# A change to a kernel

A Trainium2 kernel in raw Bass. Each change is traced through the code before it is run; then its result is given, and at the end why.

## The inputs

The reference program's inputs, by name, type and shape:

~~~text
x: float32 [4, 1024, 512]
ctx_768: float32 [4, 1024, 384]
L0_xattn_Wq: float32 [512, 1024]
L0_xattn_Wk: float32 [384, 1024]
L0_xattn_Wv: float32 [384, 1024]
L0_xattn_Wo: float32 [1024, 512]
L0_xattn_bo: float32 [512]
L0_xattn_gamma: float32 [512]
L0_xattn_beta: float32 [512]
L1_xattn_norm_w: float32 [512]
L1_xattn_wq: float32 [512, 512]
L1_xattn_wkv: float32 [384, 1024]
L1_xattn_wout: float32 [512, 512]
~~~

## The kernel

This version passes the check below. Parts that the changes do not touch are left out, as marked.

~~~python
from contextlib import ExitStack
import numpy as np
import concourse.bass as bass
from concourse import mybir
F32 = mybir.dt.float32
F32R = mybir.dt.float32r
F16 = mybir.dt.float16
ALU = mybir.AluOpType
ACT = mybir.ActivationFunctionType
AX = mybir.AxisListType
B, S, D, DC = 4, 1024, 512, 384
P = 128
TT = S // P
HALF = 512
HT = HALF // P
XC, CC = D // P, DC // P
HEADS = 16
D0, D1 = 64, D // HEADS
G0, G1 = P // D0, P // D1
TURNS0, TURNS1 = HEADS // G0, HEADS // G1
KT = S // P
LN_EPS = RMS_EPS = 1e-5
L2_EPS = 1e-12
QK_SCALE = 64.0
RING = 8
BANKS = 3
C_RING = 2
TURN = [(b, l, p) for b in range(B) for l in (0, 1) for p in range((TURNS0, TURNS1)[l])]
N_TURNS = len(TURN)
HEADS_OF = [(G0, G1)[l] for _, l, _ in TURN]
WIDTH_OF = [(D0, D1)[l] for _, l, _ in TURN]
UNITS_OF = [g // 2 for g in HEADS_OF]
ORDER = ((0, 0), (0, 1), (1, 0), (1, 1), (2, 0), (2, 1), (3, 0), (3, 1), (4, 0), (4, 1), (5, 0), (5, 1),
         (6, 0), (7, 0), (6, 1), (7, 1), (8, 0), (9, 0), (8, 1), (9, 1), (10, 0), (10, 1), (11, 0), (11, 1))
HALVES = [(b * (TURNS0 + TURNS1) + t, n) for b in range(B) for t, n in ORDER]
HALF_NO = {half: i + 1 for i, half in enumerate(HALVES)}
def first_turn(b, l):
    return TURN.index((b, l, 0))
class Entry:
    def __init__(self, kind, t, i=0):
        self.kind, self.t, self.i = kind, t, i
        self.full = self.act = self.dve = self.high = self.rope = None
        self.banks, self.before = (), ()
        self.cols, self.led = P, False
WORK = ("R", "T", "q", "k", "v", "kr", "qr", "kT", "qT", "den", "den_end", "out", "ct", "xt")
ACT_FREES = ("T", "v", "den", "ct", "xt")
HIGHS = ("q", "k", "kT", "qT")
def E(kind, t, *which):
    return [Entry(kind, t, i) for i in (which or (0,))]
def lead(kind, t, i):
    return [Entry("lead", t, (kind, i))]
def rowmaxes(t, half):
    return [Entry("R", t, (half, n, qt)) for n in range(2) for qt in range(HT)]
def transposed(l, b, half, *cs):
    return [Entry("xt", (b, l), (c, half)) for c in cs]
def context(b, *ts):
    s = []
    for t in ts:
        s += E("ct", b, t)
        if b > 0 and t + C_RING < TT:
            s += E("load_c", b, t + C_RING)
    return s
class Step:
    def __init__(self, t=None, n=None, kts=(), late=False):
        self.t, self.n, self.kts, self.late = t, n, kts, late
        self.first, self.early, self.fill, self.rest = [], [], [], []
def layer0_beside(b, p, n, t):
    nx, ah = t + 1, t + 2
    if p < 6:
        if n == 0:
            return [E("T", t, 1) + (E("k", nx, 1) if p == 0 and b > 0 else []), E("q", nx, 1), E("v", nx, 0), E("v", nx, 1)]
        return [E("T", nx, 0), E("q", ah, 0), E("k", ah, 0), E("k", ah, 1)]
    t6, t7, t8, t9 = (b * (TURNS0 + TURNS1) + i for i in (6, 7, 8, 9))
    return {(6, 0): [E("T", t6, 1), E("q", t7, 1), E("v", t7, 0) + E("T", t7, 0), E("v", t7, 1)],
            (7, 0): [[], E("kr", t8, 0), E("kr", t8, 1), []],
            (6, 1): [E("T", t7, 1), [], [], E("kT", t8, 0, 1) + E("norm_a", (b, 1), 0) + E("kr", t9, 0)],
            (7, 1): [E("norm_b", (b, 1), 0) + lead("v", t8, 0) + transposed(1, b, 0, 0, 1, 2, 3) + E("v", t8, 0) + E("qr", t8, 0),
                     E("v", t8, 1) + E("kr", t9, 1), E("qT", t8, 0), []]}[p, n]
# ... lines 79 to 94 left out
    if b < B - 1:
        nb = b + 1
        more = {(1, 0): ((1, E("load_x", nb, 0, 1) + E("load_c", nb, *range(C_RING))),),
                (1, 1): ((5, E("norm_a", (nb, 0), 0)), (6, E("norm_b", (nb, 0), 0))),
                (2, 1): ((0, E("norm_a", (nb, 0), 1)), (1, context(nb, 0, 1)), (2, context(nb, 2, 3) + transposed(0, nb, 0, 0, 1)),
                         (2, E("norm_b", (nb, 0), 1)), (3, context(nb, 4, 5) + transposed(0, nb, 0, 2, 3)), (4, context(nb, 6, 7)),
                         (5, transposed(0, nb, 1, 0, 1)), (6, transposed(0, nb, 1, 2, 3)), (7, lead("k", t12, 0))),
                (3, 0): ((0, E("k", t12, 0)), (1, E("k", t12, 1)), (2, lead("q", t12, 0)), (3, E("q", t12, 0)), (4, lead("q", t12, 1)),
                         (5, E("q", t12, 1))),
                (3, 1): ((0, lead("v", t12, 0)), (1, E("v", t12, 0)), (2, lead("v", t12, 1)), (3, E("v", t12, 1)), (4, E("T", t12, 0)),
                         (7, E("k", t13, 0) + E("q", t13, 0))),
                }.get((p, n), ())
    for at, entries in more:
        s[at] += entries
    return s
def maxima_beside(t, n):
    b, l, p = TURN[t]
    if l == 1:
        if p < TURNS1 - 1 or b == B - 1:
            return [[]] * 8
        r = rowmaxes(t + 1, 0) + rowmaxes(t + 1, 1)
        ends = (0, 0, 0, 0, 0, 0, 0, 2, 4, 6, 8, 10, 12, 14, 16, 16, 16)
        return [r[ends[8 * n + i]:ends[8 * n + i + 1]] for i in range(8)]
    if p > 5 and n == 1:
        return [[]] * 4
    if (p, n) == (5, 1):
        r = rowmaxes(t + 1, 1) + rowmaxes(t + 2, 0)[:1]
        ends = (0, 2, 5, 7, 9)
    elif (p, n) == (6, 0):
        r = rowmaxes(t + 1, 0)[1:]
        ends = (0, 2, 5, 7, 7)
    else:
        r = rowmaxes(t, 1) if p == 7 else rowmaxes(t + 1, n)
        ends = (0, 2, 4, 6, 8)
    return [r[ends[i]:ends[i + 1]] for i in range(4)]
def add_results(half, t, n, beside, maxima):
    b, l, p = TURN[t]
    outs = [Entry("out", t, n * HT + i) for i in range(HT)]
    if len(half) == 8:
        at = 0 if maxima[0] else len(beside[0])
        beside[0][at:at] = E("den", t, n)
        half[2].early += E("recip", t, n)
        half[4].early += E("norm_o", t, n)
        each = 2 if (l, p) == (0, TURNS0 - 1) else 1
        for i in range(HT // each):
            beside[4 + i][:0] = outs[i * each:(i + 1) * each]
        if (l, p) == (1, TURNS1 - 1) and n == 0 and b < B - 1:
            beside[7] += E("swap", b + 1, 0)
        return
    beside[0][:0] = E("den", t, n)
    half[1].early += E("recip", t, n)
    half[2].early += E("norm_o", t, n)
    if l == 1:
        beside[2][:0] = outs[0:2]
        beside[3][:0] = outs[2:4] + E("swap", b + 1, 1)
    elif (p, n) == (7, 0):
        beside[2][:0] = outs[0:2]
        beside[3][:0] = outs[2:4]
    else:
        beside[2][:0] = outs[0:1]
        beside[3][:0] = outs[1:2]
def make_plan():
    first = Step()
# ... lines 158 to 169 left out
    for j, (t, n) in enumerate(HALVES):
        b, l, p = TURN[t]
        n_steps = 8 if l else 4
        beside = layer1_beside(b, p, n) if l else layer0_beside(b, p, n, t)
        maxima = maxima_beside(t, n)
        per = KT // n_steps
        half = [Step(t, n, tuple(range(i * per, i * per + per))) for i in range(n_steps)]
        if j > 0:
            add_results(half, *HALVES[j - 1], beside, maxima)
        if j > 1 and TURN[HALVES[j - 1][0]][1] == 0:
            t0, n0 = HALVES[j - 2]
            if TURN[t0][1] == 0 and (TURN[t0][2], n0) != (7, 0):
                for i in range(2):
                    beside[i] = E("out", t0, n0 * HT + 2 + i) + beside[i]
        if (l, p, n) in ((0, 5, 1), (0, 6, 0)):
            beside[2] += beside[1][:1]
            beside[1] = maxima[1][1:2] + beside[1][1:]
            maxima[1] = maxima[1][::2]
        if (l, p, n) == (0, 6, 0):
            beside[2] = maxima[2][1:] + beside[2][1:] + beside[2][:1]
            maxima[2] = maxima[2][:1]
        for i, st in enumerate(half):
            at = 1 if len(maxima[i]) == 1 and not (l == 1 or (p, n) == (7, 1)) else len(maxima[i]) - 1
            st.first, st.rest = maxima[i][:at], maxima[i][at:]
            st.fill = beside[i]
        steps += half
    end = Step()
    t = N_TURNS - 1
    end.fill = E("den_end", t, 1) + E("norm_o", t, 1) + E("out", t, 4, 5, 6, 7)
    steps.append(end)
    for kinds, load in ((("q", "qr"), "load_q"), (("k", "kr"), "load_k"), (("v",), "load_v"), (("out",), "load_o")):
        for t in range(N_TURNS - 2):
            st = [st for st in steps if any(e.kind in kinds and e.t == t for e in st.fill)][-1]
            at = [n for n, e in enumerate(st.fill) if e.kind in kinds and e.t == t][-1]
            st.fill.insert(at + 1, Entry(load, t + 2))
    return steps
PLAN = make_plan()
def in_order(st):
    return st.first + st.early + st.fill + st.rest
def on_vector(st):
    at = max([n for n, e in enumerate(st.fill) if e.kind in WORK], default=0)
    if st.rest and st.fill and st.fill[at].kind in HIGHS:
        return st.first + st.early, st.fill[:at] + st.rest + st.fill[at:]
    return st.first + st.early, st.fill + st.rest
def number():
    items = {(e.kind, e.t, e.i): e for st in PLAN for e in in_order(st)}
    last = [None] * (BANKS + 4)
    n = {"full": 0, "act": 0, "dve": 0, "high": 0, "rope": 0}
    for st in PLAN:
        lasts = [e for e in st.fill if e.kind in WORK + ("lead",) and e.kind != "R"][-1:]
        for e in in_order(st):
            at_end = e in lasts
            if st.t is not None:
                e.cols = WIDTH_OF[st.t]
            led = e.kind == "lead"
            if led:
                e = items[e.i[0], e.t, e.i[1]]
                e.led = True
            if e.kind not in WORK:
                continue
            if e.led and not led:
                pass
            elif e.kind == "R":
                e.banks = e.banks or (0, 1)
            else:
                free = range(BANKS)
                if st.rest:
                    free = (2,) if at_end else (0, 1)
                free = [b for b in free if last[b] is None or last[b].full is not None]
                e.banks = (min(free, key=lambda b: (last[b].full if last[b] else 0, b)),)
            if led or not e.led:
# ... lines 241 to 256 left out
        for part in on_vector(st):
            for e in part:
                if e.kind in WORK and e.kind not in ACT_FREES:
                    n["dve"] += 1
                    e.dve = n["dve"]
    return items
ITEM = number()
UNIT = [(t, n, kt, u) for t, n in HALVES for kt in range(KT) for u in range(UNITS_OF[t])]
UNIT_NO = {unit: i for i, unit in enumerate(UNIT)}
ADD_NO = {}
# ... lines 267 to 269 left out
def half_no(t, n):
    return HALF_NO[t, n]
def buffer_of(t, n):
    return HALF_NO[t, n] % 2
def block_no(t, n, kt):
    return (half_no(t, n) - 1) * KT + kt + 1
def adds_after(t, n, kt, u):
    return ADD_NO[t, n, max(kt, 1), u]
def turn0_no(t):
    b, _, p = TURN[t]
    return b * TURNS0 + p
def norm_no(which, half):
    b, l = which
    return 4 * b + 2 * l + half + 1
def build(nc, rows, x, ctx_in, wq0, wk0, wv0, wo0, bo, gamma, beta, norm_w, wq1, wkv1, wout1,
          cos_t, sin_t, ident_t, out):
    kv1 = wkv1.rearrange("(c p) n -> p c n", p=P)
    WEIGHTS = ({"q": wq0.rearrange("(c p) n -> p c n", p=P), "k": wk0.rearrange("(c p) n -> p c n", p=P),
                "v": wv0.rearrange("(c p) n -> p c n", p=P), "o": wo0},
               {"q": wq1.rearrange("(c p) n -> p c n", p=P), "k": kv1[:, :, 0:D], "v": kv1[:, :, D:2 * D],
                "o": wout1})
    x_rows = x.rearrange("b (t p) d -> b p t d", p=P)
    c_rows = ctx_in.rearrange("b (t p) d -> b p t d", p=P)
    out_rows = out.rearrange("b (t p) d -> b p t d", p=P)
    def tokens(half):
        return slice(half * HALF, (half + 1) * HALF)
    def tile(t):
        return slice(t * P, (t + 1) * P)
    def tiles_of(half):
        return slice(half * HT, (half + 1) * HT)
    with ExitStack() as ctx:
        def sb(name, shape, dt=F32, scope=ctx):
            return scope.enter_context(nc.sbuf_tensor(name, shape, dt))
        def sem(name):
            return ctx.enter_context(nc.semaphore(name))
        ident = sb("ident", [P, P])
        ones_r = sb("ones_r", [P, P], F32R)
        ones = [sb("ones_scaled", [P, D0]), sb("ones_plain", [P, D1])]
        cos = sb("cos", [P, TT, D1])
        sin = sb("sin", [P, TT, D1])
        affine = sb("affine", [P, 3, XC])
        bo_all = sb("bo_all", [P, D])
        power = sb("power", [P, HT * G1])
        gate = sb("gate", [P, 2])
        stats = sb("stats", [P, TT, 6])
        mv = sb("mv", [P, TT, 2])
# ... lines 316 to 321 left out
        hT = sb("hT", [P, XC, S])
        cT = sb("cT", [P, CC, S])
        wq = [sb(f"wq{i}", [P, XC, P]) for i in range(2)]
        wk = [sb(f"wk{i}", [P, CC, P]) for i in range(2)]
        wv = [sb(f"wv{i}", [P, CC, P]) for i in range(2)]
        wo = [sb(f"wo{i}", [P, D]) for i in range(2)]
        v_tok = [sb(f"v_tok{i}", [P, KT, P]) for i in range(2)]
        probs = sb("probs", [P, RING, 2, HALF])
        acc = [sb(f"acc{n}", [P, G1, HALF]) for n in range(2)]
        o_sum = [sb(f"o_sum{n}", [P, HALF]) for n in range(2)]
        sums = sb("sums", [P, HALF])
        recip = sb("recip", [P, HALF])
        den_t = sb("den_t", [P, G1, HT])
        recip_t = sb("recip_t", [P, G1, HT])
        tile_max = sb("tile_max", [P, HT, G0, 2])
        neg_max = sb("neg_max", [P, HT, P])
        shift = [sb(f"shift{i}", [P, S], F32R) for i in range(2)]
        raw = [sb(f"raw_{n}", [P, TT, G1, D1]) for n in ("k", "q")]
        turned = [sb(f"turned{i}", [P, HT, G1, D1]) for i in range(2)]
        squares = [sb(f"squares{i}", [P, HT * G1, D1]) for i in range(2)]
        sumsq = [sb(f"sumsq{i}", [P, HT * G1]) for i in range(2)]
        inv = [sb(f"inv{i}", [P, HT * G1]) for i in range(2)]
        high, low = {}, {}
        for i in range(2):
            with ExitStack() as scope:
                for n in ("k", "q"):
                    high[0, n, i] = sb(f"{n}_high{i}", [P, S], F32R, scope)
                    low[0, n, i] = sb(f"{n}_low{i}", [P, S], F32R, scope)
            with ExitStack() as scope:
                for n in ("k", "q"):
                    high[1, n, i] = sb(f"{n}1_high{i}", [P, S], F16, scope)
                    low[1, n, i] = sb(f"{n}1_low{i}", [P, S], F16, scope)
            room = sb(f"operands{i}", [P, 4, S])
        scores = ctx.enter_context(nc.psum_tensor("scores", [P, 4, HALF], F32))
        o_acc = ctx.enter_context(nc.psum_tensor("o_acc", [P, HALF], F32))
        work = ctx.enter_context(nc.psum_tensor("work", [P, BANKS, HALF], F32))
# ... lines 358 to 366 left out
        resid_in = [sem(f"resid_in{i}") for i in range(2)]
        stored = [sem(f"stored{i}") for i in range(2)]
        w_in = {(n, i): sem(f"w{n}_in{i}") for n in ("q", "k", "v", "o") for i in range(2)}
        bias_ok = sem("bias_ok")
        bn_ok = sem("bn_ok")
        aggr_ok = sem("aggr_ok")
        mean_sq_step = sem("mean_sq_step")
        var_ok = sem("var_ok")
        rstd_ok = sem("rstd_ok")
        xn_ok = sem("xn_ok")
        work_full = sem("work_full")
        act_freed = sem("act_freed")
        dve_freed = sem("dve_freed")
        high_ok = sem("high_ok")
        neg_max_ok = sem("neg_max_ok")
        scores_ok = sem("scores_ok")
        exp_ok = sem("exp_ok")
        add_ok = sem("add_ok")
        av_ok = sem("av_ok")
        o_copied = sem("o_copied")
        o_norm_ok = sem("o_norm_ok")
        den_out = sem("den_out")
        den_in = sem("den_in")
        recip_ok = sem("recip_ok")
        recip_out = sem("recip_out")
        recip_in = sem("recip_in")
        squares_ok = sem("squares_ok")
        sum_step = sem("sum_step")
        sumsq_ok = sem("sumsq_ok")
        turn_step = sem("turn_step")
        scaled_ok = sem("scaled_ok")
        block = ctx.enter_context(nc.Block())
        def unit_slot(t, n, kt, u):
            return UNIT_NO[t, n, kt, u] % RING
        def unit_banks(t, n, kt, u):
            first = 2 * (UNIT_NO[t, n, kt, u] % 2)
            return slice(first, first + 2)
        def wait_freed(eng, e):
            if e.act is not None:
                eng.wait_ge(act_freed, e.act)
            else:
                eng.wait_ge(dve_freed, e.dve)
        def context_tile(b, t):
            if b == 0:
                return first_c[:, t, :], c_in[t * C_RING // TT], 16
            return c_ring[:, t % C_RING, :], c_in[t % C_RING], 16 * ((b - 1) * TT // C_RING + t // C_RING + 2)
        def maxima_banks(e):
            return work[:, 0:2, :] if e.banks[0] < BANKS else scores[:, e.banks[0] - BANKS:e.banks[1] - BANKS + 1, :]
        def run(rowmax, scored, blocks, entry, order=lambda st: (st.first + st.early, st.fill + st.rest)):
            for at, st in enumerate(PLAN):
                after = PLAN[at + 1] if at + 1 < len(PLAN) else None
                if after is not None and not st.late:
                    for kt in after.kts:
                        scored(after.t, after.n, kt)
                ahead, beside = order(st)
                for e in ahead:
                    (rowmax if e.kind == "R" else entry)(e)
                for kt in st.kts:
                    blocks(st.t, st.n, kt)
                for e in beside:
                    (rowmax if e.kind == "R" else entry)(e)
                if after is not None and st.late:
# ... lines 429 to 431 left out
        def _(sp):
            def load_weights(t, n):
                b, l, p = TURN[t]
                kinds = {"q": ("q", "qr"), "k": ("k", "kr"), "v": ("v",), "o": ("out",)}[n]
                if t >= 2:
                    sp.wait_ge(work_full, max(e.full for e in ITEM.values() if e.t == t - 2 and e.kind in kinds))
                if n == "o":
                    src, dst = WEIGHTS[l]["o"][p * P:(p + 1) * P, :], wo[t % 2][:, :]
                else:
                    src, dst = WEIGHTS[l][n][:, :, p * P:(p + 1) * P], {"q": wq, "k": wk, "v": wv}[n][t % 2][:, :, :]
                sp.dma_start(dst, src).then_inc(w_in[n, t % 2], 16)
            def load_x(b, half):
                if b > 0:
                    sp.wait_ge(work_full, ITEM["xt", (b - 1, 1), (XC - 1, half)].full)
                sp.dma_start(stage[:, tiles_of(half), :], x_rows[b, :, tiles_of(half), :]).then_inc(x_in[half], 16)
            def load_context(b, t):
                if t >= C_RING:
                    sp.wait_ge(work_full, ITEM["ct", b, t - C_RING].full)
                elif b > 1:
                    sp.wait_ge(work_full, ITEM["ct", b - 1, TT - C_RING + t].full)
                dst, done, _ = context_tile(b, t)
                sp.dma_start(dst, c_rows[b, :, t, :]).then_inc(done, 16)
            def load_resid(b, half):
                sp.dma_start(resid[:, tiles_of(half), :], x_rows[b, :, tiles_of(half), :]).then_inc(resid_in[half], 16)
            def store(b, half):
                sp.wait_ge(dve_freed, ITEM["out", first_turn(b, 1) + TURNS1 - 1, half * HT + HT - 1].dve)
                sp.dma_start(out_rows[b, :, tiles_of(half), :], resid[:, tiles_of(half), :]).then_inc(stored[half], 16)
            def send_sums(t, n):
                g, d, no = HEADS_OF[t], WIDTH_OF[t], half_no(t, n)
                sp.wait_ge(act_freed, ITEM["den", t, n].act)
                sp.dma_start(rows[0, 0:g, tokens(n)], sums[0:(g - 1) * d + 1:d, :]).then_inc(den_out, 16)
                sp.wait_ge(den_out, 16 * no)
                sp.wait_ge(recip_ok, no - 1)
                with nc.allow_non_contiguous_dma("runs of four sums"):
                    sp.dma_start(den_t[:, 0:g, :], rows[0, 0:g, tokens(n)].rearrange("h (p j) -> p h j", j=HT)).then_inc(den_in, 16)
            def send_recips(t, n):
                g, no = HEADS_OF[t], half_no(t, n)
                sp.wait_ge(recip_ok, no)
                with nc.allow_non_contiguous_dma("runs of four reciprocals"):
                    sp.dma_start(rows[1, 0:g, tokens(n)].rearrange("h (p j) -> p h j", j=HT), recip_t[:, 0:g, :]).then_inc(recip_out, 16)
                sp.wait_ge(recip_out, 16 * no)
                sp.wait_ge(o_norm_ok, no - 1)
                for h in range(G1):
                    row = h * g // G1
                    sp.dma_start(recip[h * D1:(h + 1) * D1, :], rows[1, row:row + 1, tokens(n)].to_broadcast([D1, HALF])).then_inc(recip_in, 16)
            def entry(e):
                if e.kind == "den":
                    send_sums(e.t, e.i)
                elif e.kind == "recip":
                    send_recips(e.t, e.i)
                elif e.kind in ("load_q", "load_k", "load_v", "load_o"):
                    load_weights(e.t, e.kind[-1])
                elif e.kind == "load_c":
                    load_context(e.t, e.i)
                elif e.kind == "load_x":
                    load_x(e.t, e.i)
                elif e.kind == "swap":
                    store(e.t - 1, e.i)
                    sp.wait_ge(stored[e.i], 16 * e.t)
                    load_resid(e.t, e.i)
            sp.dma_start(ident[:, :], ident_t).then_inc(ident_in, 16)
            load_x(0, 0)
            sp.dma_start(first_c[:, 0:HT, :], c_rows[0, :, 0:HT, :]).then_inc(c_in[0], 16)
            load_weights(0, "k")
            load_weights(0, "q")
            with nc.allow_non_contiguous_dma("small constants, once"):
                for n, v in enumerate((gamma, beta, norm_w)):
                    sp.dma_start(affine[:, n, :], v.rearrange("(c p) -> p c", p=P)).then_inc(affine_in, 16)
            sp.dma_start(first_c[:, HT:TT, :], c_rows[0, :, HT:TT, :]).then_inc(c_in[1], 16)
            load_x(0, 1)
            for t, n in ((0, "v"), (1, "k"), (1, "q"), (1, "v")):
                load_weights(t, n)
            for half in range(2):
                load_resid(0, half)
            with nc.allow_non_contiguous_dma("small constants, once"):
                sp.dma_start(bo_all[:, :], bo.rearrange("(a n) -> a n", a=1).to_broadcast([P, D])).then_inc(bias_in, 16)
                sp.dma_start(cos[:, :, :], cos_t.rearrange("(t p) d -> p t d", p=P)).then_inc(tables_in, 16)
                sp.dma_start(sin[:, :, :], sin_t.rearrange("(t p) d -> p t d", p=P)).then_inc(tables_in, 16)
            load_weights(0, "o")
            load_weights(1, "o")
# ... lines 512 to 514 left out
            for half in range(2):
                sp.wait_ge(stored[half], 16 * B)
        @block.tensor
        def _(pe):
            def claim(e):
                for before in e.before:
                    wait_freed(pe, before)
            def columns(e):
                return [slice(c, c + e.cols) for c in range(0, P, e.cols)]
            def part(t, r):
                return slice(t * P + r.start, t * P + r.stop)
            def rowmax(e):
                half, n, qt = e.i
                claim(e)
                pe.wait_ge(high_ok, ITEM["k", e.t, n].high)
                pe.wait_ge(high_ok, ITEM["q", e.t, half].high)
                par = e.t % 2
                for h in range(G0):
                    r = slice(h * D0, (h + 1) * D0)
                    mm = pe.matmul(maxima_banks(e)[:, h, :], high[0, "q", par][r, tile(half * HT + qt)], high[0, "k", par][r, tokens(n)],
                                   start=True, stop=True)
                mm.then_inc(work_full, 1)
            def scored(t, n, kt):
                par, l = t % 2, TURN[t][1]
                if kt == 0:
                    if l == 0:
                        wait_freed(pe, ITEM["k", t, 0])
                        wait_freed(pe, ITEM["q", t, n])
                        wait_freed(pe, ITEM["T", t, n])
                    else:
                        wait_freed(pe, ITEM["kT", t, 0])
                        wait_freed(pe, ITEM["qT", t, n])
                if kt == KT // 2:
                    wait_freed(pe, ITEM["k" if l == 0 else "kT", t, 1])
                kh, kl, qh, ql = high[l, "k", par], low[l, "k", par], high[l, "q", par], low[l, "q", par]
                if (t, n, kt) == (0, 0, 0):
                    wait_freed(pe, ITEM["R", 0, (1, 1, HT - 1)])
                units = [UNIT_NO[t, n, kt, u] for u in range(UNITS_OF[t])]
                if units[-1] >= 2:
                    pe.wait_ge(exp_ok, units[-1] - 1)
                first = 2 * (units[0] % 2)
                g, d = HEADS_OF[t], WIDTH_OF[t]
                if l == 0:
                    products = ((kh, qh), (kl, qh), (kh, ql), (None, shift[par]))
                else:
                    products = ((kh, qh), (kl, qh), (kh, ql), (kl, ql))
                for i, (kk, qq) in enumerate(products):
                    for h in range(g):
                        r = slice(h * d, (h + 1) * d)
                        k_rows = ones_r[r, :] if kk is None else kk[r, tile(kt)]
                        mm = pe.matmul(scores[:, first + h, :], k_rows, qq[r, tokens(n)], start=(i == 0), stop=(i == len(products) - 1))
                        if i == len(products) - 1 and h % 2 == 1:
                            mm.then_inc(scores_ok, 1)
            def attend(t, n, kt):
                par, g, d = t % 2, HEADS_OF[t], WIDTH_OF[t]
                if kt == 0 and half_no(t, n) > 1:
                    pe.wait_ge(o_copied, half_no(t, n) - 1)
                if n == 0 and kt in (0, KT // 2):
                    wait_freed(pe, ITEM["v", t, 2 * kt // KT])
                pe.wait_ge(exp_ok, UNIT_NO[t, n, kt, UNITS_OF[t] - 1] + 1)
                for h in range(g):
                    mm = pe.matmul(o_acc[h * d:(h + 1) * d, :], v_tok[par][:, kt, h * d:(h + 1) * d],
                                   probs[:, unit_slot(t, n, kt, h // 2), h % 2, :], start=(kt == 0), stop=(kt == KT - 1))
                mm.then_inc(av_ok, 1)
            def project(e, parts):
                w = work[:, e.banks[0], :]
                par = e.t % 2
                pe.wait_ge(w_in[e.kind[0], par], 16 * (e.t // 2 + 1))
                b, l, p = TURN[e.t]
                if p == 0:
                    if e.kind in ("k", "v"):
                        wait_freed(pe, ITEM["ct", b, HT * e.i + HT - 1])
                    elif e.kind in ("q", "qr"):
                        wait_freed(pe, ITEM["xt", (b, l), (XC - 1, e.i)])
                wt = {"k": wk, "q": wq, "v": wv}[e.kind[0]][par]
                src, n_c = (hT, XC) if e.kind[0] == "q" else (cT, CC)
# ... lines 591 to 602 left out
            def entry(e):
                if e.kind == "lead":
                    e = ITEM[e.i[0], e.t, e.i[1]]
                    claim(e)
                    project(e, 1)
                    return
                if e.kind not in WORK:
                    return
                if not e.led:
                    claim(e)
                par = e.t % 2 if e.kind not in ("ct", "xt") else None
                w = work[:, e.banks[0], :]
                if e.kind in ("q", "k", "v", "qr", "kr"):
                    mm = project(e, 2 if e.led else 0)
                elif e.kind == "T":
                    pe.wait_ge(neg_max_ok, 2 * turn0_no(e.t) + e.i + 1)
                    for j in range(HT):
                        for r in columns(e):
                            mm = pe.matmul(w[r, tile(j)], neg_max[:, j, r], ident[:, :], start=True, stop=True)
                elif e.kind in ("kT", "qT"):
                    which = "kq".index(e.kind[0])
                    pe.wait_ge(scaled_ok, ITEM[e.kind[0] + "r", e.t, e.i].rope)
                    for j in range(HT):
                        mm = pe.transpose(w[:, tile(j)], raw[which][:, HT * e.i + j, :, :].rearrange("p h d -> p (h d)"), ident[:, :])
                elif e.kind in ("den", "den_end"):
                    g, d = HEADS_OF[e.t], WIDTH_OF[e.t]
                    pe.wait_ge(add_ok, ADD_NO[e.t, e.i, KT - 1, UNITS_OF[e.t] - 1])
                    for h in range(g):
                        mm = pe.matmul(w[h * d:(h + 1) * d, :], ones[TURN[e.t][1]][:, 0:d], acc[buffer_of(e.t, e.i)][:, h, :], start=True, stop=True)
                elif e.kind == "out":
                    n = e.i // HT
                    if e.i % HT == 0:
                        pe.wait_ge(o_norm_ok, half_no(e.t, n))
                        pe.wait_ge(w_in["o", par], 16 * (e.t // 2 + 1))
                    for r in columns(e):
                        mm = pe.matmul(w[r, :], o_sum[buffer_of(e.t, n)][:, part(e.i % HT, r)], wo[par][:, :], start=True, stop=True)
                elif e.kind == "ct":
                    src, done, value = context_tile(e.t, e.i)
                    pe.wait_ge(done, value)
                    for c in range(CC):
                        mm = pe.transpose(w[:, tile(c)], src[:, tile(c)], ident[:, :])
                elif e.kind == "xt":
                    c, half = e.i
                    pe.wait_ge(xn_ok, norm_no(e.t, half))
                    for j in range(HT):
                        mm = pe.transpose(w[:, tile(j)], stage[:, HT * half + j, tile(c)], ident[:, :])
                mm.then_inc(work_full, 1)
            pe.wait_ge(ident_in, 16)
            pe.wait_ge(consts_ok, 1)
            run(rowmax, scored, attend, entry)
        @block.scalar
        def _(act):
            def scored(t, n, kt):
                for u in range(UNITS_OF[t]):
                    no = UNIT_NO[t, n, kt, u]
                    if no >= RING:
                        before = UNIT[no - RING]
                        act.wait_ge(av_ok, block_no(*before[:3]))
                        act.wait_ge(add_ok, adds_after(*before))
                    act.wait_ge(scores_ok, no + 1)
                    act.activation(probs[:, no % RING, :, :], scores[:, unit_banks(t, n, kt, u), :], ACT.Exp,
                                   scale=(1.0, float(D1) ** 0.5 / QK_SCALE ** 2)[TURN[t][1]]).then_inc(exp_ok, 1)
            def attended(t, n, kt):
                if kt == KT - 1:
                    act.wait_ge(av_ok, block_no(t, n, kt))
                    act.activation(o_sum[buffer_of(t, n)][:, :], o_acc[:, :], ACT.Copy).then_inc(o_copied, 1)
            def entry(e):
                if e.kind not in WORK or e.kind in ("out", "den_end"):
                    return
                w = work[:, e.banks[0], :]
                par = e.t % 2 if e.kind not in ("ct", "xt") else None
                if e.kind in HIGHS:
                    act.wait_ge(work_full, e.full)
                    act.activation(high[TURN[e.t][1], e.kind[0], par][:, tokens(e.i)], w, ACT.Copy).then_inc(high_ok, 1)
                elif e.kind == "T":
                    act.wait_ge(work_full, e.full)
                    act.activation(shift[par][:, tokens(e.i)], w, ACT.Copy).then_inc(act_freed, 1)
                elif e.kind == "v":
                    act.wait_ge(work_full, e.full)
                    act.activation(v_tok[par][:, tiles_of(e.i), :].rearrange("p t d -> p (t d)"), w, ACT.Copy).then_inc(act_freed, 1)
                elif e.kind in ("kr", "qr"):
                    if e.rope > 2:
                        act.wait_ge(sumsq_ok, e.rope - 2)
                    act.wait_ge(work_full, e.full)
                    act.activation(squares[e.rope % 2][:, :, :].rearrange("p a d -> p (a d)"), w, ACT.Square).then_inc(squares_ok, 1)
                elif e.kind == "den":
                    if half_no(e.t, e.i) > 1:
                        act.wait_ge(den_out, 16 * (half_no(e.t, e.i) - 1))
                    act.wait_ge(work_full, e.full)
                    act.activation(sums[:, :], w, ACT.Copy).then_inc(act_freed, 1)
                elif e.kind == "ct":
                    act.wait_ge(work_full, e.full)
                    act.activation(cT[:, :, tile(e.i)], w[:, 0:DC].rearrange("p (c j) -> p c j", j=P), ACT.Copy).then_inc(act_freed, 1)
                elif e.kind == "xt":
                    c, half = e.i
                    scale, bias = ((affine[:, 0, c:c + 1], affine[:, 1, c:c + 1]), (affine[:, 2, c:c + 1], 0.0))[e.t[1]]
                    act.wait_ge(work_full, e.full)
                    act.activation(hT[:, c, tokens(half)], w, ACT.Identity, scale=scale, bias=bias).then_inc(act_freed, 1)
            act.wait_ge(affine_in, 16 * 3)
            run(lambda e: None, scored, attended, entry)
        @block.vector
        def _(dve):
            def rowmax(e):
                half, n, qt = e.i
                if (n, qt) == (0, 0) and (e.t, half) != (0, 0):
                    dve.wait_ge(neg_max_ok, 2 * turn0_no(e.t) + half)
                dve.wait_ge(work_full, e.full)
                dve.tensor_reduce(tile_max[:, qt, :, n:n + 1], maxima_banks(e), AX.X, ALU.max, negate=True).then_inc(dve_freed, 1)
                if (n, qt) == (1, HT - 1):
                    dve.wait_ge(dve_freed, e.dve)
                    dve.tensor_reduce(neg_max[:, :, 0:D0 + 1:D0], tile_max[:, :, :, :], AX.X, ALU.min).then_inc(neg_max_ok, 1)
            def added(t, n, kt):
                if kt == 0:
                    return
                a = acc[buffer_of(t, n)]
                if kt == 1 and half_no(t, n) > 2:
                    dve.wait_ge(work_full, ITEM["den", *HALVES[half_no(t, n) - 3]].full)
                for u in range(UNITS_OF[t]):
                    heads = slice(2 * u, 2 * u + 2)
                    dve.wait_ge(exp_ok, UNIT_NO[t, n, kt, u] + 1)
                    if kt == 1:
                        before = probs[:, unit_slot(t, n, 0, u), :, :]
                    else:
                        before = a[:, heads, :]
                        dve.wait_ge(add_ok, ADD_NO[t, n, kt - 1, u])
                    dve.tensor_tensor(a[:, heads, :], before, probs[:, unit_slot(t, n, kt, u), :, :], ALU.add).then_inc(add_ok, 1)
            def normalize_sums(t, n):
                if (t, n) == HALVES[-1]:
                    dve.wait_ge(dve_freed, ITEM["den_end", t, n].dve)
                else:
                    dve.wait_ge(recip_in, 16 * G1 * half_no(t, n))
                dve.wait_ge(o_copied, half_no(t, n))
                o = o_sum[buffer_of(t, n)]
                dve.tensor_tensor(o[:, :], o[:, :], recip[:, :], ALU.mult).then_inc(o_norm_ok, 1)
            def row_stats(which, half):
                b, l = which
                no = norm_no(which, half)
                src = (stage, resid)[l]
                if l == 0:
                    dve.wait_ge(x_in[half], 16 * (b + 1))
                else:
                    dve.wait_ge(dve_freed, ITEM["out", first_turn(b, 1) - 1, half * HT + HT - 1].dve)
                for t in range(half * HT, half * HT + HT):
                    v = dve.bn_stats(stats[:, t, :], src[:, t, :])
                v.then_inc(bn_ok, 1)
                dve.wait_ge(bn_ok, no)
                dve.memset(gate[:, 0:1], 0.0)
                for t in range(half * HT, half * HT + HT):
                    v = dve.bn_aggr(mv[:, t, :], stats[:, t, :])
                v.then_inc(aggr_ok, 1)
                dve.wait_ge(aggr_ok, no)
                ts = tiles_of(half)
                if l == 0:
                    dve.tensor_scalar(var_eps[:, ts], mv[:, ts, 1], LN_EPS, None, ALU.add).then_inc(var_ok, 1)
                else:
                    step = 2 * (2 * b + half)
                    dve.tensor_tensor(mean_sq[:, ts], mv[:, ts, 0], mv[:, ts, 0], ALU.mult).then_inc(mean_sq_step, 1)
                    dve.wait_ge(mean_sq_step, step + 1)
                    dve.tensor_tensor(mean_sq[:, ts], mean_sq[:, ts], mv[:, ts, 1], ALU.add).then_inc(mean_sq_step, 1)
                    dve.wait_ge(mean_sq_step, step + 2)
                    dve.tensor_scalar(var_eps[:, ts], mean_sq[:, ts], RMS_EPS, None, ALU.add).then_inc(var_ok, 1)
            def row_norm(which, half):
                b, l = which
                if l == 1:
                    dve.wait_ge(work_full, ITEM["xt", (b, 0), (XC - 1, half)].full)
                dve.wait_ge(rstd_ok, norm_no(which, half))
                for t in range(half * HT, half * HT + HT):
                    if l == 0:
                        v = dve.tensor_scalar(stage[:, t, :], stage[:, t, :], mv[:, t, 0:1], rstd[:, t:t + 1], ALU.subtract, ALU.mult)
                    else:
                        v = dve.tensor_scalar(stage[:, t, :], resid[:, t, :], rstd[:, t:t + 1], None, ALU.mult)
                v.then_inc(xn_ok, 1)
            def rotate(e, w):
# ... lines 776 to 781 left out
                if no > 2:
                    dve.wait_ge(scaled_ok, no - 2)
                dve.tensor_reduce(sumsq[no % 2][:, :], squares[no % 2][:, :, :], AX.X, ALU.add).then_inc(sum_step, 1)
                dve.wait_ge(sum_step, no)
                dve.tensor_scalar(sumsq[no % 2][:, :], sumsq[no % 2][:, :], L2_EPS ** 2, QK_SCALE ** -2, ALU.max, ALU.mult).then_inc(sumsq_ok, 1)
# ... lines 787 to 789 left out
            def entry(e):
                w = work[:, e.banks[0], :] if e.banks and e.banks[0] < BANKS else None
                if e.kind in HIGHS:
                    l, n, par = TURN[e.t][1], e.kind[0], e.t % 2
                    hi = high[l, n, par][:, tokens(e.i)]
                    dve.wait_ge(work_full, e.full)
                    dve.wait_ge(high_ok, e.high)
                    dve.tensor_tensor(low[l, n, par][:, tokens(e.i)], w, hi.bitcast(F32) if l == 0 else hi, ALU.subtract).then_inc(dve_freed, 1)
                elif e.kind in ("kr", "qr"):
                    rotate(e, w)
                elif e.kind == "out":
                    n = e.i // HT
                    if e.i % HT == 0:
                        b, l, p = TURN[e.t]
                        if (l, p) == (0, 0):
                            dve.wait_ge(bias_ok, 2 * b + n + 1)
                    dve.wait_ge(work_full, e.full)
                    dve.tensor_tensor(resid[:, e.i, :], w, resid[:, e.i, :], ALU.add).then_inc(dve_freed, 1)
                elif e.kind == "den_end":
                    dve.wait_ge(work_full, e.full)
                    dve.reciprocal(recip[:, :], w).then_inc(dve_freed, 1)
                elif e.kind == "norm_o":
                    normalize_sums(e.t, e.i)
                elif e.kind == "recip":
                    g, no = HEADS_OF[e.t], half_no(e.t, e.i)
                    dve.wait_ge(den_in, 16 * no)
                    if no > 1:
                        dve.wait_ge(recip_out, 16 * (no - 1))
                    dve.reciprocal(recip_t[:, 0:g, :], den_t[:, 0:g, :]).then_inc(recip_ok, 1)
                elif e.kind == "norm_a":
                    row_stats(e.t, e.i)
                elif e.kind == "norm_b":
                    row_norm(e.t, e.i)
            dve.memset(ones[0][:, :], float(D0) ** 0.5)
            dve.memset(ones[1][:, :], 1.0)
            dve.memset(ones_r[:, :].bitcast(F32), 1.0)
            dve.memset(neg_max[:, :, :], 0.0).then_inc(consts_ok, 1)
            dve.wait_ge(tables_in, 16 * 2)
            run(rowmax, lambda t, n, kt: None, added, entry, on_vector)
        @block.gpsimd
        def _(pool):
            def finish_rotation(e):
                which, no, ts = "kq".index(e.kind[0]), e.rope, tiles_of(e.i)
                vec = raw[which][:, ts, :, :]
                pool.wait_ge(sumsq_ok, no)
                pool.tensor_tensor(inv[no % 2][:, :], sumsq[no % 2][:, :], power[:, :], ALU.pow).then_inc(turn_step, 1)
                pool.wait_ge(dve_freed, e.dve)
                pool.tensor_tensor(vec, vec, turned[no % 2][:, :, :, :], ALU.add).then_inc(turn_step, 1)
                pool.wait_ge(turn_step, 2 * no)
                vec = vec.rearrange("p t h d -> p (t h) d")
                pool.tensor_tensor(vec, vec, inv[no % 2][:, :].unsqueeze(2).broadcast_to([P, HT * G1, D1]), ALU.mult).then_inc(scaled_ok, 1)
            def add_bias(b, half):
                ts = tiles_of(half)
                if b == 0:
                    pool.wait_ge(xn_ok, norm_no((0, 0), 1))
                pool.wait_ge(resid_in[half], 16 * (b + 1))
                pool.tensor_tensor(resid[:, ts, :], resid[:, ts, :], bo_all[:, :].unsqueeze(1).broadcast_to([P, HT, D]), ALU.add).then_inc(bias_ok, 1)
            def entry(e):
                if e.kind in ("kr", "qr"):
                    finish_rotation(e)
                elif e.kind == "norm_a":
                    ts = tiles_of(e.i)
                    pool.wait_ge(var_ok, norm_no(e.t, e.i))
                    pool.tensor_tensor(rstd[:, ts], var_eps[:, ts], power[:, 0:HT], ALU.pow).then_inc(rstd_ok, 1)
                elif e.kind == "add_bias":
                    add_bias(e.t, e.i)
                elif e.kind == "swap":
                    add_bias(e.t, e.i)
# ... lines 858 to 861 left out
_INS = ['x', 'ctx_768', 'L0_xattn_Wq', 'L0_xattn_Wk', 'L0_xattn_Wv', 'L0_xattn_Wo', 'L0_xattn_bo', 'L0_xattn_gamma',
        'L0_xattn_beta', 'L1_xattn_norm_w', 'L1_xattn_wq', 'L1_xattn_wkv', 'L1_xattn_wout']
_OUTS = [((B, S, D), 'float32')]
def rope_tables():
    inv_freq = 1.0 / 10000.0 ** (np.arange(0, D1, 2, dtype=np.float32) / D1)
    freqs = np.einsum('i,j->ij', np.arange(S, dtype=np.float32), inv_freq)
    emb = np.concatenate([freqs, freqs], axis=-1)
    sign = np.where(np.arange(D1) < D1 // 2, -1.0, 1.0)
    return np.cos(emb).astype(np.float32), (np.sin(emb) * sign).astype(np.float32)
def kernel(**inputs):
# ... lines 872 to 880 left out
    for name, a in given.items():
        arrays[f"in_{name}_dram"] = a
        args.append(nc.dram_tensor(f"in_{name}_dram", a.shape, _mybir.dt.from_np(a.dtype), kind="ExternalInput").ap())
    for i, (shape, dtype) in enumerate(_OUTS):
        dt = _mybir.dt.from_np(_np.dtype(dtype))
        args.append(nc.dram_tensor(f"out_{i}_dram", shape, dt, kind="ExternalOutput").ap())
    rows = nc.dram_tensor("rows_dram", (2, G1, S), _mybir.dt.float32, kind="Internal").ap()
# ... lines 888 to 892 left out
~~~

## The check

Each version is built for the chip and then run in the instruction-level simulator with its race detector on. The run must end, and the outputs must be finite and agree with the reference within bounds. A version can fail by a data race, a semaphore race, a deadlock, NaN or inf, wrong values, a read of memory that it has not written, or a refusal by the build. The simulator fills memory that was never written with NaN and refuses most reads of bytes that still belong to an earlier tile.

## Change 1, to the kernel above

~~~diff
--- before.py
+++ after.py
@@ -107,6 +107,10 @@
     for at, entries in more:
         s[at] += entries
     return s
+def by_products(t, half):
+    return half == 0 and (t == 0 or TURN[t][1:] == (0, 7))
+def shifts_loaded(t, half):
+    return sum(not by_products(i, half) for i in range(t + 1) if TURN[i][1] == 0)
 def maxima_beside(t, n):
     b, l, p = TURN[t]
     if l == 1:
@@ -189,6 +193,9 @@
             beside[2] = maxima[2][1:] + beside[2][1:] + beside[2][:1]
             maxima[2] = maxima[2][:1]
         for i, st in enumerate(half):
+            for e in beside[i]:
+                if e.kind == "T" and not by_products(e.t, e.i):
+                    e.kind = "rows"
             at = 1 if len(maxima[i]) == 1 and not (l == 1 or (p, n) == (7, 1)) else len(maxima[i]) - 1
             st.first, st.rest = maxima[i][:at], maxima[i][at:]
             st.fill = beside[i]
@@ -297,6 +304,7 @@
         return slice(t * P, (t + 1) * P)
     def tiles_of(half):
         return slice(half * HT, (half + 1) * HT)
+    shift_rows = nc.dram_tensor("shift_rows_dram", (G0, S), F32, kind="Internal").ap()
     with ExitStack() as ctx:
         def sb(name, shape, dt=F32, scope=ctx):
             return scope.enter_context(nc.sbuf_tensor(name, shape, dt))
@@ -334,6 +342,7 @@
         den_t = sb("den_t", [P, G1, HT])
         recip_t = sb("recip_t", [P, G1, HT])
         tile_max = sb("tile_max", [P, HT, G0, 2])
+        neg_rows = sb("neg_rows", [P, G0, HT], F32R)
         neg_max = sb("neg_max", [P, HT, P])
         shift = [sb(f"shift{i}", [P, S], F32R) for i in range(2)]
         raw = [sb(f"raw_{n}", [P, TT, G1, D1]) for n in ("k", "q")]
@@ -379,6 +388,8 @@
         dve_freed = sem("dve_freed")
         high_ok = sem("high_ok")
         neg_max_ok = sem("neg_max_ok")
+        shift_out = sem("shift_out")
+        shift_in = [sem(f"shift_in{i}") for i in range(2)]
         scores_ok = sem("scores_ok")
         exp_ok = sem("exp_ok")
         add_ok = sem("add_ok")
@@ -474,8 +485,17 @@
                 for h in range(G1):
                     row = h * g // G1
                     sp.dma_start(recip[h * D1:(h + 1) * D1, :], rows[1, row:row + 1, tokens(n)].to_broadcast([D1, HALF])).then_inc(recip_in, 16)
+            def send_shift(t, half):
+                out_no = shifts_loaded(t, 0) + shifts_loaded(t, 1) - (half == 0)
+                sp.wait_ge(neg_max_ok, 2 * turn0_no(t) + half + 1)
+                with nc.allow_non_contiguous_dma("runs of four maxima"):
+                    sp.dma_start(shift_rows[:, tokens(half)].rearrange("h (p j) -> p h j", j=HT), neg_rows[:, :, :].bitcast(F32)).then_inc(shift_out, 16)
+                sp.wait_ge(shift_out, 16 * out_no)
+                sp.dma_start(shift[t % 2][0:D0 + 1:D0, tokens(half)].bitcast(F32), shift_rows[:, tokens(half)]).then_inc(shift_in[half], 16)
             def entry(e):
-                if e.kind == "den":
+                if e.kind == "rows":
+                    send_shift(e.t, e.i)
+                elif e.kind == "den":
                     send_sums(e.t, e.i)
                 elif e.kind == "recip":
                     send_recips(e.t, e.i)
@@ -531,7 +551,7 @@
                 par = e.t % 2
                 for h in range(G0):
                     r = slice(h * D0, (h + 1) * D0)
-                    mm = pe.matmul(maxima_banks(e)[:, h, :], high[0, "q", par][r, tile(half * HT + qt)], high[0, "k", par][r, tokens(n)],
+                    mm = pe.matmul(maxima_banks(e)[:, h, :], high[0, "q", par][r, half * HALF + qt:(half + 1) * HALF:HT], high[0, "k", par][r, tokens(n)],
                                    start=True, stop=True)
                 mm.then_inc(work_full, 1)
             def scored(t, n, kt):
@@ -540,7 +560,10 @@
                     if l == 0:
                         wait_freed(pe, ITEM["k", t, 0])
                         wait_freed(pe, ITEM["q", t, n])
-                        wait_freed(pe, ITEM["T", t, n])
+                        if by_products(t, n):
+                            wait_freed(pe, ITEM["T", t, n])
+                        else:
+                            pe.wait_ge(shift_in[n], 16 * shifts_loaded(t, n))
                     else:
                         wait_freed(pe, ITEM["kT", t, 0])
                         wait_freed(pe, ITEM["qT", t, n])
@@ -676,7 +699,8 @@
                     act.activation(high[TURN[e.t][1], e.kind[0], par][:, tokens(e.i)], w, ACT.Copy).then_inc(high_ok, 1)
                 elif e.kind == "T":
                     act.wait_ge(work_full, e.full)
-                    act.activation(shift[par][:, tokens(e.i)], w, ACT.Copy).then_inc(act_freed, 1)
+                    act.activation(shift[par][:, tokens(e.i)].rearrange("r (p j) -> r j p", j=HT), w.rearrange("r (j p) -> r j p", p=P),
+                                   ACT.Copy).then_inc(act_freed, 1)
                 elif e.kind == "v":
                     act.wait_ge(work_full, e.full)
                     act.activation(v_tok[par][:, tiles_of(e.i), :].rearrange("p t d -> p (t d)"), w, ACT.Copy).then_inc(act_freed, 1)
@@ -710,7 +734,13 @@
                 dve.tensor_reduce(tile_max[:, qt, :, n:n + 1], maxima_banks(e), AX.X, ALU.max, negate=True).then_inc(dve_freed, 1)
                 if (n, qt) == (1, HT - 1):
                     dve.wait_ge(dve_freed, e.dve)
-                    dve.tensor_reduce(neg_max[:, :, 0:D0 + 1:D0], tile_max[:, :, :, :], AX.X, ALU.min).then_inc(neg_max_ok, 1)
+                    if by_products(e.t, half):
+                        dve.tensor_reduce(neg_max[:, :, 0:D0 + 1:D0], tile_max[:, :, :, :], AX.X, ALU.min).then_inc(neg_max_ok, 1)
+                    else:
+                        out_no = shifts_loaded(e.t, 0) + shifts_loaded(e.t, 1) - (half == 0)
+                        if out_no > 1:
+                            dve.wait_ge(shift_out, 16 * (out_no - 1))
+                        dve.tensor_reduce(neg_rows[:, :, :].rearrange("p h j -> p j h"), tile_max[:, :, :, :], AX.X, ALU.min).then_inc(neg_max_ok, 1)
             def added(t, n, kt):
                 if kt == 0:
                     return
@@ -820,6 +850,8 @@
                     row_stats(e.t, e.i)
                 elif e.kind == "norm_b":
                     row_norm(e.t, e.i)
+            for i in range(2):
+                dve.memset(shift[i][:, :].bitcast(F32), 0.0)
             dve.memset(ones[0][:, :], float(D0) ** 0.5)
             dve.memset(ones[1][:, :], 1.0)
             dve.memset(ones_r[:, :].bitcast(F32), 1.0)
~~~

### Trace

1. The diff by hunk.
- `by_products` and `shifts_loaded` are new: a predicate and a count per half.
- `make_plan` renames most `T` entries to `rows`.
- `shift_rows` is a DRAM tensor [2, 1024]. `neg_rows` is SBUF [128, 2, 4] F32R, 32 bytes per partition. `shift_out` and `shift_in[2]` are new semaphores.
- SP gains `send_shift`: `neg_rows` to `shift_rows`, then to partitions 0 and 64 of `shift[t % 2]`.
- `rowmax` on PE takes queries at step 4.
- `scored` waits on `T` or on `shift_in`.
- The ACT copy of `T` permutes columns.
- DVE reduces into `neg_max` or `neg_rows`, and memsets both `shift` buffers.

2. Which entries change? TURNS0 = 8 and TURNS1 = 4, so a batch has 12 turns. `by_products` holds for (0, half 0) and for half 0 of turns 7, 19, 31, 43. The loop over `beside[i]` runs after the moves between `beside` lists, so moved entries are covered. `E("T", t, 1)` of turn 0 sits in half (0,0) and becomes `rows`. `E("T", t12, 0)` in layer 1 becomes `rows`, since t = 12 is not 0 and p = 0. `T(t7, 0)` stays. The rename precedes `number()`, so `ITEM` holds no stale key, and `scored` asks for `T` only under the same predicate. `rows` is not in `WORK`: PE and ACT return, and the printed DVE and Pool branches match nothing. The printed bank choice gives it no bank. The first step and part of `number` are left out; `T(0, 0)` must come from there.

3. Are values put at the right token? `half * HALF + qt:(half + 1) * HALF:HT` gives 128 columns; for qt = 3 it runs 3 to 511. Partition p of tile qt is therefore local token 4p + qt. `neg_rows` viewed `p j h` matches `tile_max` reduced to [128, 4, 2]. The first DMA writes row h, token 4p + j, from [p, h, j], shapes [128, 2, 4] on both sides. For the remaining `T`, w column j*128 + p goes to 4p + j through `"r (p j) -> r j p"`. Both paths agree.

4. What about the other 126 partitions of `shift`? The last product multiplies `ones_r[r, :]` by all 64 rows of a head. `dve.memset(shift[i]...)` zeroes them before the `neg_max` memset that raises `consts_ok`; PE waits for it. The DMA touches rows 0 and 64 only. A `T` copy writes every row, with zeros from the zeroed columns of `neg_max`. DMA writes follow `neg_max_ok`, raised on DVE after the memsets. No NaN and no stale row.

5. Do the counts agree? `out_no` is 1 for (0,1), 0+1. Turn 1 gives 1+2-1 = 2 and 3. Turn 6 gives 6+7-1 = 12 and 13. Turn 7 half 1 gives 6+8 = 14. Turn 12 gives 7+9-1 = 15, then 16. Sends in plan order are exactly these. `shift_in[0]` reaches 16 at turn 1 and 96 at turn 6; `shift_in[1]` reaches 16 at turn 0 and 128 at turn 7. All match `scored`.

6. Can `neg_rows` be overwritten under its DMA? DVE waits `shift_out >= 16 * (out_no - 1)`. The DMA numbered `out_no` cannot yet exist, because SP waits for this reduction's `neg_max_ok`. The full increment means the earlier transfer ended. Closed for both memory and semaphore.

7. Can `shift_rows` or `shift_in` be reused too soon, since SP never waits for its second DMA? The next write of half 0 belongs to turn t+1 and needs the last R(t+1, half 0), issued in half (t,0). PE issued `scored(t, 0, 0)`, with its wait on `shift_in[0]`, earlier in program order. For half 1, R(t+1, half 1) lies in half (t,1), also after that wait. The odd case is turn 7 half 1: its last maxima are in step 3 of half (7,0). `run` calls `scored(6, 1, 0)` at the start of that step, before `first` and `rest`, because ordinary steps have `late` false. So the load is complete before work_full, DVE and SP lead to the overwrite.

8. Can the load hit `shift[t % 2]` while turn t-2 is read? R(t, half) is issued after every `scored(t-2, half, kt)`: for turn 7 half 1, R lies in half (7,0), after half (5,1). The Trainium skill (TensorE) states that MATMULs start and complete in program order, so `work_full` for R covers those reads. Turn 12 follows turn 6 by a whole layer. Closed.

9. Is there a wait cycle? DVE at the end of R(t+1, half 0), step 3 of half (t,0), needs the send of (t, half 1), placed at step 0 there. That send needs maxima from half (t-1,1). At step 0 SP first serves `den`, which depends on ACT and PE of the same step; `recip` comes at step 1. R(t+1, half 1) ends in step 3 of (t,1), and the needed send is at its step 0. For turn 6 half 1, its last maximum is in step 3 of (5,1), and send 12 is at step 0. In layer 1, half-0 maxima end at step 1 of (3,1), send 15 is at step 4, half-1 maxima end at step 5. `scored(12, 0, 0)` is at step 7. Weight loads wait for PE entries earlier in the plan. No cycle appears.

10. Does removing `T` drop an ordering for `neg_max`? It is now rewritten only at turns 0, 7, 19 and so on. The reading `T` precedes many R entries on PE whose `work_full` DVE awaits. The `tile_max` guard on `neg_max_ok` still counts one increment per half, 14 at (7, half 0); the reduction of that half raises it to 15, matching PE's wait of 2*7+0+1.

11. Are operands legal? The DMA partition step 64 is in dim 0. Both DMA sides are F32 by bitcast, so HWDGE makes no cast. The strided stationary operand is a single free dim of 128. ACT reads PSUM and writes SBUF with 3-D patterns. DVE writes F32R elsewhere already through `low`. A reduction with F32R output is new, but it is a `min`, not an accumulation; whether the builder objects is not shown. Rounding the shift is harmless: numerator and denominator use the same one. Space grows 32 bytes and the full total is unseen.

12. No fault follows from the printed lines. The riskiest access is rewriting `shift_rows` without an SP wait on `shift_in`; PE's `pe.wait_ge(shift_in[n], ...)` before the next turn's maxima closes it. The forecast is a pass, with the F32R reduction and unseen plan lines as the remaining doubt.

Verdict before the run: it passes the check (chance of passing: 80 in 100).

### Result

The version passed the check. It also gave the right result on a Trainium2 chip.

## Why change 1 passed

A near version deadlocked:

~~~text
DeadlockException: Deadlock detected!
simulate(): machine quiescent with 28 timeline(s) still parked — deadlock:
  core 0 I-2248: parked on SemWait { wait: SyncWait { sync_type: semaphore, id: 135, ant_name: Some("shift_in0"), wait_mode: sem_ge_imm, wait_value: Some(16), wait_reg: None }, receive_overhead_ns: 12 }
  core 0 I-27966: parked on SemWait { wait: SyncWait { sync_type: semaphore, id: 137, ant_name: Some("scores_ok"), wait_mode: sem_ge_imm, wait_value: Some(1), wait_reg: None }, receive_overhead_ns: 8 }
[cut]
~~~

From that version to this one:

~~~diff
--- before.py
+++ after.py
@@ -109,5 +109,5 @@
     return s
 def by_products(t, half):
-    return TURN[t][1:] == (0, 7) and half == 0
+    return half == 0 and (t == 0 or TURN[t][1:] == (0, 7))
 def shifts_loaded(t, half):
     return sum(not by_products(i, half) for i in range(t + 1) if TURN[i][1] == 0)
~~~

The place that could most easily break is the match between `by_products` and the entries actually renamed. `e.kind = "rows"` is set only in the loop over `beside[i]` of each half. The printed `beside` lists hold no `E("T", 0, 0)`: they give `E("T", t, 1)`, `E("T", nx, 0)` and the later ones. So the opening half's entry must come from `first = Step()`, whose contents are left out, and it stays `T`. SP's `entry` calls `send_shift` only for `rows`.

The passing predicate has `t == 0`, so `scored(0, 0, 0)` takes `wait_freed(pe, ITEM["T", t, n])`, `rowmax` fills `neg_max`, and the `T` copy fills `shift[0]`.

In the near version `by_products(0, 0)` is false. PE then waits for `16 * shifts_loaded(0, 0)` = 16 on `shift_in[0]`, which no send for that half supplies. The message shows this: I-2248 is parked on `shift_in0` at 16, and I-27966 on `scores_ok` at 1, so no first score was signalled. DVE would likely stop as well: `out_no` for (0, half 1) becomes 2, and its wait asks for `shift_out` at 16.

The rule, from the code: a half awaited through `shift_in` must be a half whose entry was renamed.

The trace in hindsight. The forecast was right. Step 2 decided it: `by_products` holds for (0, half 0), so the branch in `scored` asks for `T` there, and turn 0 half 0 stays `T`. That step rested on the left-out first step.

Step 7 is false in "The next write of half 0 belongs to turn t+1": turn 7 half 0 goes by products, so after turn 6 the next such write is turn 12. Half 1 likewise goes from turn 7 to turn 12. Its ordering argument still holds, since `scored(6, 0, 0)` and `scored(7, 1, 0)` come long before those maxima.

The pass settles step 11's doubt whether the build takes the F32R reduction, and step 9's search for a cycle. The chip run, not the simulator, settles the chip result.

To carry over. When a change reroutes some plan entries by a predicate, check that every entry the consumer's wait classes as rerouted is reached by the renaming loop, including entries built outside that loop such as a first step.
